# A change to a kernel

A Trainium2 kernel in raw Bass. Each change is traced through the code before it is run; then its result is given, and at the end why.

## The inputs

From the reference program:

~~~python
kernel_name = 'mk_gnn_preln_d2_gnn_r32_10fe89'
~~~

The reference program's inputs, by name, type and shape:

~~~text
x: float32 [50000, 128]
src: int32 [50000]
dst: int32 [50000]
edge_attr_64: float32 [50000, 64]
L0_gnn_Wq: float32 [128, 128]
L0_gnn_bq: float32 [128]
L0_gnn_Wk: float32 [128, 128]
L0_gnn_bk: float32 [128]
L0_gnn_Wv: float32 [128, 128]
L0_gnn_bv: float32 [128]
L0_gnn_Wskip: float32 [128, 128]
L0_gnn_bskip: float32 [128]
L1_gnn_W_kernel: float32 [128, 256]
L1_gnn_W_bias: float32 [256]
L1_gnn_We_kernel: float32 [64, 128]
L1_gnn_We_bias: float32 [128]
~~~

## The kernel

This version passes the check below. Parts that the changes do not touch are left out, as marked.

~~~python
from contextlib import ExitStack
import numpy as np
import concourse.bass as bass
from concourse import mybir
from concourse.alu_op_type import AluOpType as ALU
F32 = mybir.dt.float32
BF16 = mybir.dt.bfloat16
I32 = mybir.dt.int32
ACT = mybir.ActivationFunctionType
AX_X = mybir.AxisListType.X
N, D, E, HEADS, DE = 50000, 128, 50000, 4, 64
CH = D // HEADS
NODES = 100
TILES = N // NODES
WIN = 128
B = 10
BATCHES = TILES // B
PAIRS = B // 2
BH = B * HEADS
FIRST = PAIRS - 1
EPS = 1e-5
BIG = 3.0e38
SCALE = 1.0 / float(np.sqrt(CH))
ROWS = 125
EROWS = E // ROWS
TG = TILES // ROWS
RSQRT_BITS = float(0x5F3759DF)
NEWTON = 3
N_IDX, N_SEG, N_STAT, N_TILE, N_MID, N_FIN = 4, 3, 4 + 3 * NEWTON, 3 * PAIRS, 4, 4 * PAIRS
N_OUT = 3 * PAIRS
STAT_STEPS = N_STAT + 1
T_DVE = (STAT_STEPS + 8, STAT_STEPS + 6)
T_ACT = (3, 2)
T_PE = (2, 2)
C_DVE = (STAT_STEPS + 16, STAT_STEPS + 4)
C_ACT = (4, 2)
C_PE = (5, 2)
NEVER = 2.0 * TILES
class Batch:
    def __init__(self, off, i=None):
        self.off, self.i = off, i
    def plus(self, n):
        return Batch(self.off + n, self.i)
# ... lines 44 to 49 left out
    def count(self, per, n):
        return self.off * per + n if self.known else self.i * (2 * per) + (self.off * per + n)
    def half(self, per, n):
        return (self.off // 2) * per + n if self.known else self.i * per + ((self.off // 2) * per + n)
def wait(eng, sem, value):
    if isinstance(value, int) and value <= 0:
        return
    eng.wait_ge(sem, value)
def pairs_ahead(k, j):
    return k.plus(j // PAIRS), j % PAIRS
def exists(k):
    return not k.known or 0 <= k.off < BATCHES
def steps(eng, body, first, last):
    inner = first + 3
    rounds = (last - 2 - inner) // 2
    for n in range(first, inner):
        body(Batch(n))
    with eng.Fori(0, rounds) as i:
        for n in (inner, inner + 1):
            body(Batch(n, i))
    for n in range(inner + 2 * rounds, last + 1):
        body(Batch(n))
def build(nc, x, edges, ea, Wq, bq, Wk, bk, Wv, bv, Ws, bs, W1, b1, We, be, out):
    x1 = nc.dram_tensor("x1_rows", (N, D), F32, kind="Internal").ap()
    starts_dram = nc.dram_tensor("window_starts", (2 * TG, ROWS), I32, kind="Internal").ap()
    with ExitStack() as ctx:
        def sb(name, shape, dt=F32):
            return ctx.enter_context(nc.sbuf_tensor("sb_" + name, shape, dt))
        def bank(name):
            return ctx.enter_context(nc.psum_tensor("ps_" + name, [128, 512], F32))
        def sem(name):
            return ctx.enter_context(nc.semaphore(name))
# ... lines 82 to 87 left out
        w0 = sb("w0", [128, 4, D])
# ... lines 89 to 100 left out
        cmp1 = sb("cmp1", [ROWS, TG, EROWS])
# ... lines 102 to 115 left out
        unsorted = sb("unsorted", [1, 3])
        tile_no = sb("tile_no", [1, TILES])
        zeros = sb("zeros", [1, TILES])
        run_len = sb("run_len", [1, TILES])
        is_long = sb("is_long", [1, TILES])
        later = sb("later", [1, TILES])
        later_min = sb("later_min", [1, TILES])
        chunk_lo = sb("chunk_lo", [1, TILES])
        chunk_hi = sb("chunk_hi", [1, TILES])
        long_count_f = sb("long_count_f", [1, 1])
# ... lines 126 to 162 left out
        shift = sb("shift", [128, 2, 2 * B])
        hn = sb("hn", [NODES, 2, 2, D])
        hs = sb("hs", [128, 2, 2, D])
        hT = sb("hT", [128, 2, 2, 2, 128])
        qkv = sb("qkv", [128, 2, B, 3 * D])
        prod = sb("prod", [128, 2, D])
        alpha = sb("alpha", [128, 2, 128])
# ... lines 170 to 183 left out
        ps_hT, ps_qkv = banks[0:2], banks[2:4]
# ... lines 185 to 200 left out
        list_step = sem("list_step")
# ... lines 202 to 258 left out
        L0, L1 = Layer(0), Layer(1)
# ... lines 260 to 288 left out
        def _(sp):
# ... lines 290 to 316 left out
            def windows(k):
                p = k.par
                wait(sp, L0.idx, k.plus(-2).count(N_IDX, 2))
                sp.wait_ge(starts_in, 16)
                for t in range(B):
                    start = sp.value_load(starts[0:1, bass.ds(k.count(B, t), 1)], min_val=0, max_val=E - WIN)
                    sp.dma_start(rows_i[t:t + 1, p, :],
                                 edges[bass.ds(start, WIN), :].rearrange("(o e) two -> o (e two)", o=1)
                                 ).then_inc(L0.win[p], 16)
            def features(k):
                p = k.par
                wait(sp, L1.agg, k.plus(-2).count(B, B))
                sp.wait_ge(starts_in, 16)
                for t in range(B):
                    start = sp.value_load(starts[0:1, bass.ds(k.count(B, t), 1)], min_val=0, max_val=E - WIN)
                    sp.dma_start(eaw[:, p, t, 0:DE], ea[bass.ds(start, WIN), :]).then_inc(L1.ea[p], 16)
            def nodes(L, k, table, part):
                p = k.par
                first, last = ((0, 2 * FIRST), (2 * FIRST, B))[part]
                wait(sp, L.tile, k.plus(-2).count(N_TILE, 3 * last // 2))
                rows = table[bass.ds(k.count(B * NODES, first * NODES), (last - first) * NODES), :]
                sp.dma_start(xn[:, p, first:last, :], rows.rearrange("(t n) d -> n t d", n=NODES)
                             ).then_inc(L.xn[part][p], 16)
# ... lines 340 to 344 left out
            def step(L, table, to, done, per, k):
                if exists(k.plus(1)):
                    nodes(L, k.plus(1), table, 1)
                    if L is L1:
                        features(k.plus(1))
                if L is L0 and exists(k.plus(3)):
                    windows(k.plus(3))
                if exists(k.plus(2)):
                    nodes(L, k.plus(2), table, 0)
                if exists(k.plus(-1)):
                    store(L, k.plus(-1), to, done, per)
            windows(Batch(0))
            for part in (0, 1):
                nodes(L0, Batch(0), x, part)
            nodes(L0, Batch(1), x, 0)
            windows(Batch(1))
            windows(Batch(2))
            steps(sp, lambda k: step(L0, x, x1, L0.fin, N_FIN, k), 0, BATCHES)
            def long_rows(L, S, table):
                def before(i, tile, n):
                    sp.wait_ge(S.dve_tile, i * T_DVE[S.n])
                    sp.sem_inc(S.go, 1)
                    sp.dma_start(xn[:, 0, 0, :], table[bass.ds(tile * NODES, NODES), :]).then_inc(S.rows, 16)
                return before
# ... lines 369 to 445 left out
        def _(dve):
# ... lines 447 to 499 left out
            dve.wait_ge(bias_step, 3)
            dve.tensor_tensor(bres[:, 1, :], bres[:, 0, :], bpart[:, 1, :], ALU.subtract).then_inc(bias_step, 1)
            dve.wait_ge(bias_step, 4)
            dve.tensor_copy(bpart[:, 2, :], bres[:, 1, :]).then_inc(bias_step, 1)
# ... lines 504 to 506 left out
            def list_long_tiles():
                lo = starts[0:1, TILES:2 * TILES]
                hi = starts[0:1, TILES + 1:2 * TILES + 1]
                dve.wait_ge(starts_in, 16)
                dve.tensor_tensor(run_len[:], hi, starts[0:1, 0:TILES], ALU.subtract)
                dve.tensor_scalar(chunk_lo[:], lo, 1.0 / ROWS, -1.0, ALU.mult, ALU.add)
                dve.tensor_scalar(chunk_hi[:], hi, 1.0 / ROWS, 2.0, ALU.mult, ALU.add)
                dve.wait_ge(falls_summed, 1)
                dve.tensor_scalar(unsorted[:, 0:1], ps_mT[0:1, 0:1], 1.0, None, ALU.min).then_inc(list_step, 1)
                dve.wait_ge(list_step, 4)
                dve.tensor_scalar(unsorted[:, 1:2], unsorted[:, 0:1], -1.0, 1.0, ALU.mult, ALU.add)
                dve.tensor_scalar(unsorted[:, 2:3], unsorted[:, 0:1], float(EROWS), None, ALU.mult)
                dve.tensor_scalar(is_long[:], run_len[:], float(WIN), unsorted[:, 0:1], ALU.is_gt, ALU.max
                                  ).then_inc(list_step, 1)
                dve.wait_ge(list_step, 5)
                dve.tensor_scalar(first_chunk[:], chunk_lo[:], 0.0, unsorted[:, 1:2], ALU.max, ALU.mult)
                dve.tensor_scalar(end_chunk[:], chunk_hi[:], unsorted[:, 2:3], float(EROWS), ALU.max, ALU.min
                                  ).then_inc(list_step, 1)
                dve.tensor_reduce(long_count_f[:], is_long[:], AX_X, ALU.add).then_inc(list_step, 1)
                dve.tensor_scalar(later[:], is_long[:], -NEVER, NEVER, ALU.mult, ALU.add).then_inc(list_step, 1)
                dve.wait_ge(list_step, 8)
                dve.tensor_copy(long_count[:], long_count_f[:]).then_inc(list_step, 1)
                dve.tensor_tensor(later[:], later[:], tile_no[:], ALU.add).then_inc(list_step, 1)
                dve.wait_ge(list_step, 10)
                dve.tensor_tensor_scan(later_min[:, ::-1], zeros[:, ::-1], later[:, ::-1], 2 * NEVER,
                                       ALU.add, ALU.min).then_inc(list_step, 1)
                dve.wait_ge(list_step, 11)
                dve.tensor_scalar(next_long[:], later_min[:], float(TILES - 1), None, ALU.min).then_inc(list_step, 1)
            def idx_rows(k):
                p = k.par
                dve.wait_ge(L0.win[p], k.half(16 * B, 16 * B))
                wait(dve, L0.turned_idx, k.plus(-2).count(1, 1))
                wait(dve, L0.spread, k.plus(-2).count(1, 1))
                pairs = rows_i[:, p, :].rearrange("b (e two) -> b e two", two=2)
                dve.tensor_copy(rows_f[:, p, 0, :], pairs[:, :, 0]).then_inc(L0.idx, 1)
                dve.tensor_scalar(rows_f[:, p, 1, :], pairs[:, :, 1], n0tab[:, bass.ds(k.count(1, 0), 1)], None,
                                  ALU.subtract).then_inc(L0.idx, 1)
            def idx_cols(k):
                dve.wait_ge(L0.turned_idx, k.count(1, 1))
                cols = bass.ds(k.count(B, 0), B)
                dve.tensor_copy(src_all[:, cols], ps_misc[:, 0:B]).then_inc(L0.idx, 1)
                dve.tensor_copy(drel_all[:, cols], ps_misc[:, B:2 * B]).then_inc(L0.idx, 1)
            def gather_cols(L, k):
                dve.wait_ge(L0.idx, k.count(N_IDX, 3))
                wait(dve, L.gat[k.par], k.half(16 * B, 0))
                dve.tensor_scalar(src_idx[:, k.par, :], src_all[:, bass.ds(k.count(B, 0), B)], 0, None, ALU.add
                                  ).then_inc(L.cols, 1)
            def segment_mask(k):
                p = k.par
                dve.wait_ge(L0.spread, k.count(1, 1))
                wait(dve, L0.seg, k.plus(-1).count(N_SEG, N_SEG))
                dve.tensor_copy(drep[:], ps_misc[0:BH, 0:WIN]).then_inc(L0.seg, 1)
                dve.wait_ge(L0.seg, k.count(N_SEG, 1))
                dve.tensor_tensor(dne[:], drep[:, 1:WIN], drep[:, 0:WIN - 1], ALU.not_equal).then_inc(L0.seg, 1)
                dve.wait_ge(L0.seg, k.count(N_SEG, 2))
                dve.tensor_scalar(segm[:, p, 1:WIN], dne[:], -BIG, None, ALU.mult).then_inc(L0.seg, 1)
            def members(L, k, first, last, used):
                p, tiles = k.par, last - first
                dve.wait_ge(L0.idx, k.count(N_IDX, 4))
                wait(dve, L.agg, used)
                dve.tensor_tensor(member[:, p, first:last, :],
                                  drel_all[:, bass.ds(k.count(B, first), tiles)].unsqueeze(2)
                                  .to_broadcast([128, tiles, NODES]),
                                  iota[:].unsqueeze(1).to_broadcast([128, tiles, NODES]), ALU.is_equal
                                  ).then_inc(L.member, 1)
            def source_stats(L, k):
                p = k.par
                dve.wait_ge(L.gat[p], k.half(16 * B, 16 * B))
                wait(dve, L.stat, k.plus(-2).count(N_STAT, 1))
                for t in range(B):
                    ins = dve.bn_stats(st[:, p, B + t, :], xs[:, p, t, :])
                ins.then_inc(L.bn, 1)
            def node_stats(L, k, part):
                p = k.par
                first, last = ((0, 2 * FIRST), (2 * FIRST, B))[part]
                dve.wait_ge(L.xn[part][p], k.half(16, 16))
                if part == 0:
                    wait(dve, L.stat, k.plus(-2).count(N_STAT, 1))
                for t in range(first, last):
                    ins = dve.bn_stats(st[0:NODES, p, t, :], xn[:, p, t, :])
                if part == 1:
                    ins.then_inc(L.bn, 1)
# ... lines 589 to 612 left out
            def stat_step(L, k, n):
                if n == 0:
                    dve.wait_ge(L.bn, k.count(2, 2))
                    wait(dve, L.shift, k.plus(-1).count(1, 1))
                else:
                    dve.wait_ge(L.stat, k.count(N_STAT, n))
                if n == N_STAT - 1:
                    wait(dve, L.relu, k.plus(-2).count(2 * B, 2 * B))
                stat_math(n, k.par, slice(0, 2 * B)).then_inc(L.shift if n == N_STAT else L.stat, 1)
            def all_stats(L, k):
                source_stats(L, k)
                node_stats(L, k, 0)
                node_stats(L, k, 1)
                for n in range(N_STAT + 1):
                    stat_step(L, k, n)
# ... lines 628 to 636 left out
            def below_max(k):
                p = k.par
                dve.wait_ge(L0.maxT, k.count(1, 1))
                wait(dve, L0.exp, k.plus(-1).count(1, 1))
                dve.tensor_tensor(dl[:], alpha[:, p, 0:BH], ps_misc[:, 0:BH], ALU.subtract).then_inc(L0.mid, 1)
            def weigh(k):
                p = k.par
                dve.wait_ge(L0.exp, k.count(1, 1))
                wait(dve, L0.agg, k.plus(-2).count(PAIRS, PAIRS))
                split = dict(h=HEADS)
                dve.tensor_tensor(vw[:, p, :, 0:D].rearrange("e t (h c) -> e t h c", **split),
                                  qkv[:, p, :, 2 * D:3 * D].rearrange("e t (h c) -> e t h c", **split),
                                  vw[:, p, :, D:D + HEADS].unsqueeze(3).to_broadcast([128, B, HEADS, CH]),
                                  ALU.mult).then_inc(L0.mid, 1)
            def pair_scores(k, j):
                p = k.par
                dve.wait_ge(L0.dv, k.count(PAIRS, j + 1))
                dve.wait_ge(L0.qkv_sb, k.count(B, 2 * j + 2))
                wait(dve, L0.tile, k.count(N_TILE, 3 * j))
                t2 = slice(2 * j, 2 * j + 2)
                dve.tensor_tensor(prod[:], ps_dv[:, 2 * D:4 * D].rearrange("e (t c) -> e t c", t=2),
                                  qkv[:, p, t2, D:2 * D], ALU.mult).then_inc(L0.tile, 1)
                if j == 0:
                    wait(dve, L0.fin, k.plus(-2).count(N_FIN, N_FIN))
                dve.tensor_tensor(xsk[:, p, t2, :], xn[:, p, t2, :],
                                  ps_dv[0:NODES, 0:2 * D].rearrange("e (t c) -> e t c", t=2), ALU.add
                                  ).then_inc(L0.tile, 1)
                dve.wait_ge(L0.tile, k.count(N_TILE, 3 * j + 1))
                if j == 0:
                    wait(dve, L0.mid, k.plus(-2).count(N_MID, 3))
                dve.tensor_reduce(alpha[:, p, 2 * HEADS * j:2 * HEADS * (j + 1)],
                                  prod[:].rearrange("e t (h c) -> e (t h) c", h=HEADS), AX_X, ALU.add
                                  ).then_inc(L0.tile, 1)
            def out_step(k, j, n):
                p = k.par
                t2 = slice(2 * j, 2 * j + 2)
                a = ps_pair[j % 2][0:NODES, 0:2 * (D + 4)].rearrange("n (t c) -> n t c", t=2)
                if n == 0:
                    dve.wait_ge(L0.agg, k.count(PAIRS, j + 1))
                wait(dve, L0.fin, k.count(N_FIN, 4 * j + n))
                if n == 0:
                    dve.tensor_scalar(den[:], a[:, :, D:D + HEADS], 1e-16, None, ALU.add).then_inc(L0.fin, 1)
                elif n == 1:
                    dve.reciprocal(rden[:], den[:]).then_inc(L0.fin, 1)
                elif n == 2:
                    dve.tensor_tensor(att[:].rearrange("n t (h c) -> n t h c", h=HEADS),
                                      a[:, :, 0:D].rearrange("n t (h c) -> n t h c", h=HEADS),
                                      rden[:].unsqueeze(3).to_broadcast([NODES, 2, HEADS, CH]), ALU.mult
                                      ).then_inc(L0.fin, 1)
                else:
                    if j == 0:
                        wait(dve, L0.stored[p], k.half(16, 0))
                        dve.wait_ge(L0.tile, k.count(N_TILE, N_TILE))
                    dve.tensor_tensor(xo[:, p, t2, :], att[:], xsk[:, p, t2, :], ALU.add).then_inc(L0.fin, 1)
            def step0(k):
                this, prev, nxt, nxt2 = (exists(k.plus(n)) for n in (0, -1, 1, 2))
                def out_and_stats(j, first):
                    for n in range(4):
                        if prev:
                            out_step(k.plus(-1), j, n)
                        if nxt and first is not None and first + n <= N_STAT:
                            stat_step(L0, k.plus(1), first + n)
                if this:
                    segment_mask(k)
                if nxt2:
                    idx_rows(k.plus(2))
                if prev:
                    pair_scores(k.plus(-1), PAIRS - 1)
                if nxt2:
                    idx_cols(k.plus(2))
                    gather_cols(L0, k.plus(2))
                if nxt:
                    node_stats(L0, k.plus(1), 0)
                if prev:
                    segment_max(k.plus(-1))
                if nxt:
                    node_stats(L0, k.plus(1), 1)
                    stat_step(L0, k.plus(1), 0)
                if this:
                    pair_scores(k, 0)
                if nxt:
                    stat_step(L0, k.plus(1), 1)
                if prev:
                    below_max(k.plus(-1))
                if nxt:
                    for n in (2, 3):
                        stat_step(L0, k.plus(1), n)
                if prev:
                    weigh(k.plus(-1))
                if nxt:
                    stat_step(L0, k.plus(1), 4)
                if this:
                    pair_scores(k, 1)
                out_and_stats(0, 5)
                for n in range(9, STAT_STEPS):
                    if nxt:
                        stat_step(L0, k.plus(1), n)
                    if this and n == 10:
                        pair_scores(k, 2)
                out_and_stats(1, None)
                out_and_stats(2, None)
                if this:
                    pair_scores(k, 3)
                if nxt:
                    members(L0, k.plus(1), 0, 6, k.plus(-1).count(PAIRS, 3))
                out_and_stats(3, None)
                out_and_stats(4, None)
                if nxt:
                    members(L0, k.plus(1), 6, B, k.plus(-1).count(PAIRS, PAIRS))
                if nxt2:
                    source_stats(L0, k.plus(2))
            for n in range(2):
                idx_rows(Batch(n))
                idx_cols(Batch(n))
                gather_cols(L0, Batch(n))
            list_long_tiles()
            members(L0, Batch(0), 0, 6, 0)
            members(L0, Batch(0), 6, B, 0)
            all_stats(L0, Batch(0))
            source_stats(L0, Batch(1))
            steps(dve, step0, 0, BATCHES)
            def sum_step(k, j, n):
                p, q = k.par, (k.par * PAIRS + j) % 2
                t2 = slice(2 * j, 2 * j + 2)
                a = ps_self[q][0:NODES, 0:2 * D].rearrange("n (t c) -> n t c", t=2)
                m = ps_msg[q][0:NODES, 0:2 * (D + 4)].rearrange("n (t c) -> n t c", t=2)
                if n == 0:
                    dve.wait_ge(L1.qkv, k.count(B, 2 * j + 2))
                    wait(dve, L1.tile, k.count(N_OUT, 3 * j))
                    dve.tensor_tensor(yself[:], xn[:, p, t2, :], a, ALU.add).then_inc(L1.tile, 1)
                elif n == 1:
                    dve.tensor_scalar(deg[:], m[:, :, D:D + 1], 1.0, None, ALU.max).then_inc(L1.tile, 1)
                else:
                    dve.wait_ge(L1.tile, k.count(N_OUT, 3 * j + 2))
                    if j == 0:
                        wait(dve, L1.stored[p], k.half(16, 0))
                    for t in range(2):
                        ins = dve.scalar_tensor_tensor(xo[:, p, 2 * j + t, :], m[:, t, 0:D], deg[:, t, :],
                                                       yself[:, t, :], ALU.mult, ALU.add)
                    ins.then_inc(L1.tile, 1)
# ... lines 777 to 805 left out
                def before(i, tile, n):
                    base = i * T_DVE[S.n]
                    dve.wait_ge(S.rows, i * 16)
                    dve.bn_stats(st[0:NODES, 0, 0, :], xn[:, 0, 0, :]).then_inc(S.dve_tile, 1)
                    for m in range(STAT_STEPS):
                        dve.wait_ge(S.dve_tile, base + (1 + m))
                        stat_math(m, 0, slice(0, 1)).then_inc(S.dve_tile, 1)
                    dve.memset(acc[:], 0.0).then_inc(S.dve_tile, 1)
                    dve.memset(run_max[:], -BIG).then_inc(S.dve_tile, 1)
                    dve.wait_ge(S.pe_tile, i * T_PE[S.n] + 2)
                    if S is S0:
                        ins = dve.tensor_tensor(xsk[:, 0, 0, :], xn[:, 0, 0, :], ps_dv[0:NODES, 0:D], ALU.add)
                    else:
                        ins = dve.tensor_tensor(yself[:, 0, :], xn[:, 0, 0, :], ps_self[0][0:NODES, 0:D], ALU.add)
                    ins.then_inc(S.dve_tile, 1)
# ... lines 821 to 913 left out
        def _(act):
            def relu_pair(L, k, j, freed_sem, freed):
                p, q = k.par, (k.par * PAIRS + j) % 2
                if j == 0:
                    act.wait_ge(L.shift, k.count(1, 1))
                wait(act, freed_sem, freed)
                for t in range(2):
                    n = 2 * j + t
                    nc.scalar.activation(hn[:, q, t, :], xn[:, p, n, :], ACT.Relu,
                                         scale=rstd[0:NODES, p, n:n + 1], bias=shift[0:NODES, p, n:n + 1]
                                         ).then_inc(L.relu, 1)
                    nc.scalar.activation(hs[:, q, t, :], xs[:, p, n, :], ACT.Relu,
                                         scale=rstd[:, p, B + n:B + n + 1], bias=shift[:, p, B + n:B + n + 1]
                                         ).then_inc(L.relu, 1)
            def copy_hT(k, j):
                q = (k.par * PAIRS + j) % 2
                act.wait_ge(L0.hT, k.count(PAIRS, j + 1))
                wait(act, L0.dv, k.count(PAIRS, j - 1))
                src = ps_hT[q][:, :].rearrange("c (t s n) -> c t s n", t=2, s=2)
                nc.scalar.copy(hT[:, q, :, 0, 0:NODES], src[:, :, 0, 0:NODES])
                nc.scalar.copy(hT[:, q, :, 1, :], src[:, :, 1, :]).then_inc(L0.hT_sb, 1)
            def copy_qkv(k, j):
                p = k.par
                for t in range(2 * j, 2 * j + 2):
                    act.wait_ge(L0.qkv, k.count(B, t + 1))
                    if t == 0:
                        wait(act, L0.mid, k.plus(-2).count(N_MID, 4))
                    nc.scalar.copy(qkv[:, p, t, :], ps_qkv[t % 2][:, 0:3 * D]).then_inc(L0.qkv_sb, 1)
            def copy_memberT(k, g):
                t, n = 4 * g, min(4, B - 4 * g)
                act.wait_ge(L0.mT, k.count(3, g + 1))
                if g == 0:
                    wait(act, L0.dv, k.plus(-2).count(PAIRS, PAIRS))
                nc.scalar.copy(memberT[:, k.par, t:t + n, :],
                               ps_mT[0:NODES, 0:n * WIN].rearrange("n (t e) -> n t e", e=WIN)).then_inc(L0.mT_sb, 1)
            def exps(k):
                p = k.par
                act.wait_ge(L0.mid, k.count(N_MID, 3))
                wait(act, L0.agg, k.plus(-2).count(PAIRS, PAIRS))
                nc.scalar.activation(vw[:, p, :, D:D + HEADS], dl[:].rearrange("e (t h) -> e t h", h=HEADS),
                                     ACT.Exp, scale=SCALE).then_inc(L0.exp, 1)
            def step0(k):
                this, prev = exists(k), exists(k.plus(-1))
                for j in range(PAIRS):
                    ahead, a = pairs_ahead(k, j + 2)
                    if exists(ahead) and (this or a >= 2):
                        relu_pair(L0, ahead, a, L0.hT, ahead.count(PAIRS, a - 1))
                    ahead, a = pairs_ahead(k, j + 1)
                    if exists(ahead) and (this or a >= 1):
                        copy_hT(ahead, a)
                    if this and j == 0:
                        copy_memberT(k, 1)
                    if this:
                        copy_qkv(k, j)
                    if this and j == 0:
                        copy_memberT(k, 2)
                    if prev and j == 1:
                        exps(k.plus(-1))
                if exists(k.plus(1)):
                    copy_memberT(k.plus(1), 0)
# ... lines 974 to 995 left out
                def before(i, tile, n):
                    act.wait_ge(S.dve_tile, i * T_DVE[S.n] + (1 + STAT_STEPS))
                    nc.scalar.activation(hn[:, 0, 0, :], xn[:, 0, 0, :], ACT.Relu, scale=rstd[0:NODES, 0, 0:1],
                                         bias=shift[0:NODES, 0, 0:1]).then_inc(S.act_tile, 1)
                    act.wait_ge(S.pe_tile, i * T_PE[S.n] + 1)
                    nc.scalar.copy(hT[:, 0, 0, 0, 0:NODES], ps_hT[0][:, 0:NODES]).then_inc(S.act_tile, 1)
                    if S is S0:
                        act.wait_ge(S.pe_tile, i * T_PE[0] + 2)
                        nc.scalar.copy(qkv[0:NODES, 0, 0, 0:D], ps_qkv[0][0:NODES, 0:D]).then_inc(S.act_tile, 1)
# ... lines 1005 to 1034 left out
        def _(pe):
# ... lines 1036 to 1040 left out
            nc.tensor.transpose(ps_misc[0:2 * TG, 0:ROWS], st_f[:], ident[0:ROWS, 0:ROWS]).then_inc(starts_turned, 1)
            pe.wait_ge(list_step, 3)
            nc.tensor.matmul(ps_mT[0:1, 0:1], falls_any[:], ones[0:ROWS, 0:1], start=True, stop=True
                             ).then_inc(falls_summed, 1)
# ... lines 1045 to 1049 left out
            def turn_idx(k):
                p = k.par
                pe.wait_ge(L0.idx, k.count(N_IDX, 2))
                wait(pe, L0.idx, k.plus(-1).count(N_IDX, N_IDX))
                wait(pe, L0.seg, k.plus(-2).count(N_SEG, 1))
                wait(pe, L0.mid, k.plus(-4).count(N_MID, 3))
                pe.sem_inc(L0.small_turn, 1)
                nc.tensor.transpose(ps_misc[:, 0:B], rows_f[:, p, 0, :], ident[0:B, 0:B])
                nc.tensor.transpose(ps_misc[:, B:2 * B], rows_f[:, p, 1, :], ident[0:B, 0:B]
                                    ).then_inc(L0.turned_idx, 1)
            def spread_rows(k):
                wait(pe, L0.fin, k.plus(-2).count(N_FIN, 4 * 3 + 3))
                wait(pe, L0.mid, k.plus(-2).count(N_MID, 3))
                pe.wait_ge(L0.idx, k.plus(1).count(N_IDX, N_IDX) if exists(k.plus(1)) else
                           k.count(N_IDX, N_IDX))
                nc.tensor.matmul(ps_misc[0:BH, 0:WIN], rep[:], rows_f[:, k.par, 1, :], start=True, stop=True
                                 ).then_inc(L0.spread, 1)
            def turn_members(k, g):
                p, t = k.par, 4 * g
                if g < 2:
                    pe.wait_ge(L0.member, k.count(2, g + 1))
                wait(pe, L0.mT_sb, k.count(3, g))
                for n in range(min(4, B - t)):
                    last = nc.tensor.transpose(ps_mT[0:NODES, n * WIN:(n + 1) * WIN], member[:, p, t + n, :], ident[:])
                last.then_inc(L0.mT, 1)
            def turn_h(k, j):
                q = (k.par * PAIRS + j) % 2
                pe.wait_ge(L0.relu, k.count(2 * B, 4 * j + 4))
                wait(pe, L0.hT_sb, k.count(PAIRS, j - 1))
                out4 = ps_hT[q][:, :].rearrange("c (t s n) -> c t s n", t=2, s=2)
                for t in range(2):
                    nc.tensor.transpose(out4[:, t, 0, 0:NODES], hn[:, q, t, :], ident[0:NODES, 0:NODES])
                    last = nc.tensor.transpose(out4[:, t, 1, :], hs[:, q, t, :], ident[:])
                last.then_inc(L0.hT, 1)
            def project(k, j):
                q = (k.par * PAIRS + j) % 2
                pe.wait_ge(L0.hT_sb, k.count(PAIRS, j + 1))
                for t in range(2):
                    n = 2 * j + t
                    wait(pe, L0.qkv_sb, k.count(B, n - 1))
                    nc.tensor.matmul(ps_qkv[n % 2][:, 0:D], hT[:, q, t, 0, :], w0[:, 0, :], start=True, stop=False)
                    nc.tensor.matmul(ps_qkv[n % 2][:, 0:D], ones_b[:], bsplit[:, 0:D], start=False, stop=True)
                    kv = ps_qkv[n % 2][:, D:3 * D]
                    nc.tensor.matmul(kv, hT[:, q, t, 1, :], w0[:, 1:3, :].rearrange("c j n -> c (j n)"),
                                     start=True, stop=False)
                    nc.tensor.matmul(kv, ones_b[:], bsplit[:, D:3 * D], start=False, stop=True
                                     ).then_inc(L0.qkv, 1)
            def skip_and_qe(k, j):
                p, q = k.par, (k.par * PAIRS + j) % 2
                pe.wait_ge(L0.qkv_sb, k.count(B, 2 * j + 2))
                if j == 0:
                    pe.wait_ge(L0.mT_sb, k.count(3, 3))
                    wait(pe, L0.tile, k.plus(-1).count(N_TILE, N_TILE))
                else:
                    pe.wait_ge(L0.tile, k.count(N_TILE, 3 * j - 1))
                for t in range(2):
                    sk = ps_dv[:, t * D:(t + 1) * D]
                    nc.tensor.matmul(sk, hT[:, q, t, 0, :], w0[:, 3, :], start=True, stop=False)
                    nc.tensor.matmul(sk, ones_b[:], bsplit[:, 3 * D:4 * D], start=False, stop=True)
                for t in range(2):
                    last = nc.tensor.matmul(ps_dv[:, (2 + t) * D:(3 + t) * D], memberT[:, p, 2 * j + t, :],
                                            qkv[0:NODES, p, 2 * j + t, 0:D], start=True, stop=True)
                last.then_inc(L0.dv, 1)
            def turn_alpha(k):
                if not exists(k.plus(1)):
                    wait(pe, L0.fin, k.plus(-1).count(N_FIN, 4 * 3 + 3))
                pe.wait_ge(L0.tile, k.count(N_TILE, N_TILE))
                pe.wait_ge(L0.seg, k.plus(1).count(N_SEG, 1) if exists(k.plus(1)) else
                           k.count(N_SEG, 1))
                if exists(k.plus(3)):
                    pe.wait_ge(L0.idx, k.plus(3).count(N_IDX, N_IDX))
                nc.tensor.transpose(ps_misc[:, 0:WIN], alpha[:, k.par, :], ident[:]).then_inc(L0.aT, 1)
            def turn_max(k):
                pe.wait_ge(L0.mid, k.count(N_MID, 2))
                pe.sem_inc(L0.small_turn, 1)
                nc.tensor.transpose(ps_misc[:, 0:BH], smax[:], ident[0:BH, 0:BH]).then_inc(L0.maxT, 1)
            def aggregate(k, j):
                p = k.par
                pe.wait_ge(L0.mid, k.count(N_MID, 4))
                wait(pe, L0.fin, k.count(N_FIN, 4 * j - 5 if j > 1 else -1))
                for t in range(2):
                    last = nc.tensor.matmul(ps_pair[j % 2][0:NODES, t * (D + 4):(t + 1) * (D + 4)],
                                            member[:, p, 2 * j + t, :], vw[:, p, 2 * j + t, :],
                                            start=True, stop=True)
                last.then_inc(L0.agg, 1)
            def step0(k):
                this, prev = exists(k), exists(k.plus(-1))
                if this:
                    spread_rows(k)
                for j in range(PAIRS):
                    behind, a = pairs_ahead(k, j - 1)
                    if exists(behind) and (this or j == 0):
                        skip_and_qe(behind, a)
                    if this and j == 0 and exists(k.plus(2)):
                        turn_idx(k.plus(2))
                    ahead, a = pairs_ahead(k, j + 1)
                    if this and exists(ahead):
                        turn_h(ahead, a)
                    if this and j == 0:
                        turn_members(k, 1)
                    if this:
                        project(k, j)
                    if this and j == 0:
                        turn_members(k, 2)
                    if prev:
                        if j == 0:
                            turn_alpha(k.plus(-1))
                        if j == 1:
                            turn_max(k.plus(-1))
                        for n in ((), (), (0,), (1, 2), (3, 4))[j]:
                            aggregate(k.plus(-1), n)
                if exists(k.plus(1)):
                    turn_members(k.plus(1), 0)
            for n in range(2):
                turn_idx(Batch(n))
            turn_h(Batch(0), 0)
            turn_members(Batch(0), 0)
            steps(pe, step0, 0, BATCHES)
            def turn_and_sum(k, t):
                p, q = k.par, (k.par * PAIRS + t // 2) % 2
                pe.wait_ge(L1.relu, k.count(2 * B, 2 * t + 2))
                if t == 0:
                    pe.wait_ge(L1.member, k.count(1, 1))
                    pe.wait_ge(L1.ea[p], k.half(16 * B, 16 * B))
                wait(pe, L1.hT_sb, k.count(B, t - 1))
                ps = ps_t1[t % 2]
                nc.tensor.transpose(ps[:, 0:NODES], hn[:, q, t % 2, :], ident[0:NODES, 0:NODES])
# ... lines 1177 to 1198 left out
                def before(i, tile, n):
                    pe.wait_ge(S.act_tile, i * T_ACT[S.n] + 1)
                    nc.tensor.transpose(ps_hT[0][:, 0:NODES], hn[:, 0, 0, :], ident[0:NODES, 0:NODES]
                                        ).then_inc(S.pe_tile, 1)
                    pe.wait_ge(S.act_tile, i * T_ACT[S.n] + 2)
                    rows = hT[:, 0, 0, 0, 0:NODES]
                    if S is S0:
                        targets = ((ps_qkv[0], w0[:, 0, :], 0), (ps_dv, w0[:, 3, :], 3 * D))
                    else:
                        targets = ((ps_self[0], w1[:, 0:D], 4 * D),)
                    for to, w, b in targets:
                        nc.tensor.matmul(to[0:NODES, 0:D], rows, w, start=True, stop=False)
                        last = nc.tensor.matmul(to[0:NODES, 0:D], ones_b[:, 0:NODES], bsplit[:, b:b + D],
                                                start=False, stop=True)
                    last.then_inc(S.pe_tile, 1)
# ... lines 1214 to 1255 left out
_ORDER = ["x", "edges", "edge_attr_64", "L0_gnn_Wq", "L0_gnn_bq", "L0_gnn_Wk", "L0_gnn_bk", "L0_gnn_Wv", "L0_gnn_bv",
          "L0_gnn_Wskip", "L0_gnn_bskip", "L1_gnn_W_kernel", "L1_gnn_W_bias", "L1_gnn_We_kernel", "L1_gnn_We_bias"]
def kernel(**inputs):
# ... lines 1259 to 1264 left out
    args = [nc.dram_tensor(n, a.shape, mybir.dt.from_np(a.dtype), kind="ExternalInput").ap() for n, a in ins.items()]
    out = nc.dram_tensor("out_rows", (N, D), F32, kind="ExternalOutput").ap()
# ... lines 1267 to 1270 left out
~~~

## The check

Each version is built for the chip and then run in the instruction-level simulator with its race detector on. The run must end, and the outputs must be finite and agree with the reference within bounds. A version can fail by a data race, a semaphore race, a deadlock, NaN or inf, wrong values, a read of memory that it has not written, or a refusal by the build. The simulator fills memory that was never written with NaN and refuses most reads of bytes that still belong to an earlier tile. The race detector takes semaphore waits and drains, with what follows from them, as order. Queue order serves between TensorE's matmuls and transposes, except in the row-tile case below; on another engine it does not order a compute instruction's write after an earlier compute instruction's read, whatever the distance. It also counts as data races, when nothing orders them, two engines on one PSUM bank and 32-partition quadrant, reads included; two matmuls from different row tiles of one tiling mode into one bank and quadrant; and two Pool instructions in which different Q7 cores both read or both write the same 16 partitions, the cores being counted from each operand's start partition. A wait on an engine's compute instruction covers its earlier compute instructions. Most reads of SBUF or PSUM bytes last written under another tensor's name are refused, padding included.

## Change 1, to the kernel above

~~~diff
--- before.py
+++ after.py
@@ -116,9 +116,8 @@
         unsorted = sb("unsorted", [1, 3])
         tile_no = sb("tile_no", [1, TILES])
         zeros = sb("zeros", [1, TILES])
-        run_len = sb("run_len", [1, TILES])
-        is_long = sb("is_long", [1, TILES])
-        later = sb("later", [1, TILES])
+        cmp1_row = cmp1[0:1, :, :].rearrange("o g r -> o (g r)")
+        run_len, is_long, later = (cmp1_row[:, n * TILES:(n + 1) * TILES] for n in range(3))
         later_min = sb("later_min", [1, TILES])
         chunk_lo = sb("chunk_lo", [1, TILES])
         chunk_hi = sb("chunk_hi", [1, TILES])
@@ -163,7 +162,7 @@
         shift = sb("shift", [128, 2, 2 * B])
         hn = sb("hn", [NODES, 2, 2, D])
         hs = sb("hs", [128, 2, 2, D])
-        hT = sb("hT", [128, 2, 2, 2, 128])
+        hT = sb("hT", [128, PAIRS, 2, 2, 128])
         qkv = sb("qkv", [128, 2, B, 3 * D])
         prod = sb("prod", [128, 2, D])
         alpha = sb("alpha", [128, 2, 128])
@@ -347,8 +346,8 @@
                     nodes(L, k.plus(1), table, 1)
                     if L is L1:
                         features(k.plus(1))
-                if L is L0 and exists(k.plus(3)):
-                    windows(k.plus(3))
+                if L is L0 and exists(k.plus(4)):
+                    windows(k.plus(4))
                 if exists(k.plus(2)):
                     nodes(L, k.plus(2), table, 0)
                 if exists(k.plus(-1)):
@@ -356,9 +355,10 @@
             windows(Batch(0))
             for part in (0, 1):
                 nodes(L0, Batch(0), x, part)
+            windows(Batch(1))
             nodes(L0, Batch(1), x, 0)
-            windows(Batch(1))
             windows(Batch(2))
+            windows(Batch(3))
             steps(sp, lambda k: step(L0, x, x1, L0.fin, N_FIN, k), 0, BATCHES)
             def long_rows(L, S, table):
                 def before(i, tile, n):
@@ -508,7 +508,7 @@
                 lo = starts[0:1, TILES:2 * TILES]
                 hi = starts[0:1, TILES + 1:2 * TILES + 1]
                 dve.wait_ge(starts_in, 16)
-                dve.tensor_tensor(run_len[:], hi, starts[0:1, 0:TILES], ALU.subtract)
+                dve.tensor_tensor(run_len, hi, starts[0:1, 0:TILES], ALU.subtract)
                 dve.tensor_scalar(chunk_lo[:], lo, 1.0 / ROWS, -1.0, ALU.mult, ALU.add)
                 dve.tensor_scalar(chunk_hi[:], hi, 1.0 / ROWS, 2.0, ALU.mult, ALU.add)
                 dve.wait_ge(falls_summed, 1)
@@ -516,17 +516,17 @@
                 dve.wait_ge(list_step, 4)
                 dve.tensor_scalar(unsorted[:, 1:2], unsorted[:, 0:1], -1.0, 1.0, ALU.mult, ALU.add)
                 dve.tensor_scalar(unsorted[:, 2:3], unsorted[:, 0:1], float(EROWS), None, ALU.mult)
-                dve.tensor_scalar(is_long[:], run_len[:], float(WIN), unsorted[:, 0:1], ALU.is_gt, ALU.max
+                dve.tensor_scalar(is_long, run_len, float(WIN), unsorted[:, 0:1], ALU.is_gt, ALU.max
                                   ).then_inc(list_step, 1)
                 dve.wait_ge(list_step, 5)
                 dve.tensor_scalar(first_chunk[:], chunk_lo[:], 0.0, unsorted[:, 1:2], ALU.max, ALU.mult)
                 dve.tensor_scalar(end_chunk[:], chunk_hi[:], unsorted[:, 2:3], float(EROWS), ALU.max, ALU.min
                                   ).then_inc(list_step, 1)
-                dve.tensor_reduce(long_count_f[:], is_long[:], AX_X, ALU.add).then_inc(list_step, 1)
-                dve.tensor_scalar(later[:], is_long[:], -NEVER, NEVER, ALU.mult, ALU.add).then_inc(list_step, 1)
+                dve.tensor_reduce(long_count_f[:], is_long, AX_X, ALU.add).then_inc(list_step, 1)
+                dve.tensor_scalar(later, is_long, -NEVER, NEVER, ALU.mult, ALU.add).then_inc(list_step, 1)
                 dve.wait_ge(list_step, 8)
                 dve.tensor_copy(long_count[:], long_count_f[:]).then_inc(list_step, 1)
-                dve.tensor_tensor(later[:], later[:], tile_no[:], ALU.add).then_inc(list_step, 1)
+                dve.tensor_tensor(later, later, tile_no[:], ALU.add).then_inc(list_step, 1)
                 dve.wait_ge(list_step, 10)
                 dve.tensor_tensor_scan(later_min[:, ::-1], zeros[:, ::-1], later[:, ::-1], 2 * NEVER,
                                        ALU.add, ALU.min).then_inc(list_step, 1)
@@ -689,22 +689,15 @@
                         dve.wait_ge(L0.tile, k.count(N_TILE, N_TILE))
                     dve.tensor_tensor(xo[:, p, t2, :], att[:], xsk[:, p, t2, :], ALU.add).then_inc(L0.fin, 1)
             def step0(k):
-                this, prev, nxt, nxt2 = (exists(k.plus(n)) for n in (0, -1, 1, 2))
+                this, prev, nxt, nxt2, nxt3 = (exists(k.plus(n)) for n in (0, -1, 1, 2, 3))
                 def out_and_stats(j, first):
                     for n in range(4):
                         if prev:
                             out_step(k.plus(-1), j, n)
                         if nxt and first is not None and first + n <= N_STAT:
                             stat_step(L0, k.plus(1), first + n)
-                if this:
-                    segment_mask(k)
-                if nxt2:
-                    idx_rows(k.plus(2))
                 if prev:
                     pair_scores(k.plus(-1), PAIRS - 1)
-                if nxt2:
-                    idx_cols(k.plus(2))
-                    gather_cols(L0, k.plus(2))
                 if nxt:
                     node_stats(L0, k.plus(1), 0)
                 if prev:
@@ -715,31 +708,37 @@
                 if this:
                     pair_scores(k, 0)
                 if nxt:
-                    stat_step(L0, k.plus(1), 1)
+                    for n in (1, 2, 3):
+                        stat_step(L0, k.plus(1), n)
                 if prev:
                     below_max(k.plus(-1))
                 if nxt:
-                    for n in (2, 3):
+                    for n in (4, 5, 6, 7):
                         stat_step(L0, k.plus(1), n)
                 if prev:
                     weigh(k.plus(-1))
                 if nxt:
-                    stat_step(L0, k.plus(1), 4)
+                    for n in (8, 9):
+                        stat_step(L0, k.plus(1), n)
                 if this:
                     pair_scores(k, 1)
-                out_and_stats(0, 5)
-                for n in range(9, STAT_STEPS):
-                    if nxt:
-                        stat_step(L0, k.plus(1), n)
-                    if this and n == 10:
-                        pair_scores(k, 2)
+                out_and_stats(0, 10)
+                if nxt:
+                    segment_mask(k.plus(1))
+                if nxt3:
+                    idx_rows(k.plus(3))
+                if nxt3:
+                    idx_cols(k.plus(3))
+                    gather_cols(L0, k.plus(3))
                 out_and_stats(1, None)
+                if this:
+                    pair_scores(k, 2)
                 out_and_stats(2, None)
-                if this:
-                    pair_scores(k, 3)
                 if nxt:
                     members(L0, k.plus(1), 0, 6, k.plus(-1).count(PAIRS, 3))
                 out_and_stats(3, None)
+                if this:
+                    pair_scores(k, 3)
                 out_and_stats(4, None)
                 if nxt:
                     members(L0, k.plus(1), 6, B, k.plus(-1).count(PAIRS, PAIRS))
@@ -749,10 +748,14 @@
                 idx_rows(Batch(n))
                 idx_cols(Batch(n))
                 gather_cols(L0, Batch(n))
+            segment_mask(Batch(0))
+            idx_rows(Batch(2))
+            idx_cols(Batch(2))
             list_long_tiles()
             members(L0, Batch(0), 0, 6, 0)
             members(L0, Batch(0), 6, B, 0)
             all_stats(L0, Batch(0))
+            gather_cols(L0, Batch(2))
             source_stats(L0, Batch(1))
             steps(dve, step0, 0, BATCHES)
             def sum_step(k, j, n):
@@ -928,10 +931,10 @@
             def copy_hT(k, j):
                 q = (k.par * PAIRS + j) % 2
                 act.wait_ge(L0.hT, k.count(PAIRS, j + 1))
-                wait(act, L0.dv, k.count(PAIRS, j - 1))
+                wait(act, L0.dv, k.plus(-1).count(PAIRS, j + 1))
                 src = ps_hT[q][:, :].rearrange("c (t s n) -> c t s n", t=2, s=2)
-                nc.scalar.copy(hT[:, q, :, 0, 0:NODES], src[:, :, 0, 0:NODES])
-                nc.scalar.copy(hT[:, q, :, 1, :], src[:, :, 1, :]).then_inc(L0.hT_sb, 1)
+                nc.scalar.copy(hT[:, j, :, 0, 0:NODES], src[:, :, 0, 0:NODES])
+                nc.scalar.copy(hT[:, j, :, 1, :], src[:, :, 1, :]).then_inc(L0.hT_sb, 1)
             def copy_qkv(k, j):
                 p = k.par
                 for t in range(2 * j, 2 * j + 2):
@@ -955,14 +958,14 @@
             def step0(k):
                 this, prev = exists(k), exists(k.plus(-1))
                 for j in range(PAIRS):
-                    ahead, a = pairs_ahead(k, j + 2)
-                    if exists(ahead) and (this or a >= 2):
-                        relu_pair(L0, ahead, a, L0.hT, ahead.count(PAIRS, a - 1))
                     ahead, a = pairs_ahead(k, j + 1)
                     if exists(ahead) and (this or a >= 1):
                         copy_hT(ahead, a)
                     if this and j == 0:
                         copy_memberT(k, 1)
+                    ahead, a = pairs_ahead(k, j + 2)
+                    if exists(ahead) and (this or a >= 2):
+                        relu_pair(L0, ahead, a, L0.hT, ahead.count(PAIRS, a - 1))
                     if this:
                         copy_qkv(k, j)
                     if this and j == 0:
@@ -1050,18 +1053,17 @@
             def turn_idx(k):
                 p = k.par
                 pe.wait_ge(L0.idx, k.count(N_IDX, 2))
-                wait(pe, L0.idx, k.plus(-1).count(N_IDX, N_IDX))
+                if k.known and k.off < 3:
+                    wait(pe, L0.idx, k.plus(-1).count(N_IDX, N_IDX))
                 wait(pe, L0.seg, k.plus(-2).count(N_SEG, 1))
-                wait(pe, L0.mid, k.plus(-4).count(N_MID, 3))
                 pe.sem_inc(L0.small_turn, 1)
                 nc.tensor.transpose(ps_misc[:, 0:B], rows_f[:, p, 0, :], ident[0:B, 0:B])
                 nc.tensor.transpose(ps_misc[:, B:2 * B], rows_f[:, p, 1, :], ident[0:B, 0:B]
                                     ).then_inc(L0.turned_idx, 1)
             def spread_rows(k):
-                wait(pe, L0.fin, k.plus(-2).count(N_FIN, 4 * 3 + 3))
                 wait(pe, L0.mid, k.plus(-2).count(N_MID, 3))
-                pe.wait_ge(L0.idx, k.plus(1).count(N_IDX, N_IDX) if exists(k.plus(1)) else
-                           k.count(N_IDX, N_IDX))
+                if k.known and k.off < 2:
+                    pe.wait_ge(L0.idx, k.plus(1).count(N_IDX, N_IDX))
                 nc.tensor.matmul(ps_misc[0:BH, 0:WIN], rep[:], rows_f[:, k.par, 1, :], start=True, stop=True
                                  ).then_inc(L0.spread, 1)
             def turn_members(k, g):
@@ -1082,20 +1084,19 @@
                     last = nc.tensor.transpose(out4[:, t, 1, :], hs[:, q, t, :], ident[:])
                 last.then_inc(L0.hT, 1)
             def project(k, j):
-                q = (k.par * PAIRS + j) % 2
                 pe.wait_ge(L0.hT_sb, k.count(PAIRS, j + 1))
                 for t in range(2):
                     n = 2 * j + t
                     wait(pe, L0.qkv_sb, k.count(B, n - 1))
-                    nc.tensor.matmul(ps_qkv[n % 2][:, 0:D], hT[:, q, t, 0, :], w0[:, 0, :], start=True, stop=False)
+                    nc.tensor.matmul(ps_qkv[n % 2][:, 0:D], hT[:, j, t, 0, :], w0[:, 0, :], start=True, stop=False)
                     nc.tensor.matmul(ps_qkv[n % 2][:, 0:D], ones_b[:], bsplit[:, 0:D], start=False, stop=True)
                     kv = ps_qkv[n % 2][:, D:3 * D]
-                    nc.tensor.matmul(kv, hT[:, q, t, 1, :], w0[:, 1:3, :].rearrange("c j n -> c (j n)"),
+                    nc.tensor.matmul(kv, hT[:, j, t, 1, :], w0[:, 1:3, :].rearrange("c j n -> c (j n)"),
                                      start=True, stop=False)
                     nc.tensor.matmul(kv, ones_b[:], bsplit[:, D:3 * D], start=False, stop=True
                                      ).then_inc(L0.qkv, 1)
             def skip_and_qe(k, j):
-                p, q = k.par, (k.par * PAIRS + j) % 2
+                p = k.par
                 pe.wait_ge(L0.qkv_sb, k.count(B, 2 * j + 2))
                 if j == 0:
                     pe.wait_ge(L0.mT_sb, k.count(3, 3))
@@ -1104,20 +1105,19 @@
                     pe.wait_ge(L0.tile, k.count(N_TILE, 3 * j - 1))
                 for t in range(2):
                     sk = ps_dv[:, t * D:(t + 1) * D]
-                    nc.tensor.matmul(sk, hT[:, q, t, 0, :], w0[:, 3, :], start=True, stop=False)
+                    nc.tensor.matmul(sk, hT[:, j, t, 0, :], w0[:, 3, :], start=True, stop=False)
                     nc.tensor.matmul(sk, ones_b[:], bsplit[:, 3 * D:4 * D], start=False, stop=True)
                 for t in range(2):
                     last = nc.tensor.matmul(ps_dv[:, (2 + t) * D:(3 + t) * D], memberT[:, p, 2 * j + t, :],
                                             qkv[0:NODES, p, 2 * j + t, 0:D], start=True, stop=True)
                 last.then_inc(L0.dv, 1)
             def turn_alpha(k):
+                wait(pe, L0.fin, k.plus(-1).count(N_FIN, 4 * 3 + 3))
+                pe.wait_ge(L0.tile, k.count(N_TILE, N_TILE))
+                if k.known and k.off == 0:
+                    pe.wait_ge(L0.idx, k.plus(3).count(N_IDX, N_IDX))
                 if not exists(k.plus(1)):
-                    wait(pe, L0.fin, k.plus(-1).count(N_FIN, 4 * 3 + 3))
-                pe.wait_ge(L0.tile, k.count(N_TILE, N_TILE))
-                pe.wait_ge(L0.seg, k.plus(1).count(N_SEG, 1) if exists(k.plus(1)) else
-                           k.count(N_SEG, 1))
-                if exists(k.plus(3)):
-                    pe.wait_ge(L0.idx, k.plus(3).count(N_IDX, N_IDX))
+                    wait(pe, L0.seg, k.count(N_SEG, 1))
                 nc.tensor.transpose(ps_misc[:, 0:WIN], alpha[:, k.par, :], ident[:]).then_inc(L0.aT, 1)
             def turn_max(k):
                 pe.wait_ge(L0.mid, k.count(N_MID, 2))
@@ -1126,6 +1126,10 @@
             def aggregate(k, j):
                 p = k.par
                 pe.wait_ge(L0.mid, k.count(N_MID, 4))
+                if j == 1 and exists(k.plus(4)):
+                    pe.wait_ge(L0.idx, k.plus(4).count(N_IDX, N_IDX))
+                elif j == 1 and exists(k.plus(2)):
+                    pe.wait_ge(L0.seg, k.plus(2).count(N_SEG, 1))
                 wait(pe, L0.fin, k.count(N_FIN, 4 * j - 5 if j > 1 else -1))
                 for t in range(2):
                     last = nc.tensor.matmul(ps_pair[j % 2][0:NODES, t * (D + 4):(t + 1) * (D + 4)],
@@ -1134,34 +1138,36 @@
                 last.then_inc(L0.agg, 1)
             def step0(k):
                 this, prev = exists(k), exists(k.plus(-1))
-                if this:
-                    spread_rows(k)
                 for j in range(PAIRS):
-                    behind, a = pairs_ahead(k, j - 1)
-                    if exists(behind) and (this or j == 0):
-                        skip_and_qe(behind, a)
-                    if this and j == 0 and exists(k.plus(2)):
-                        turn_idx(k.plus(2))
                     ahead, a = pairs_ahead(k, j + 1)
                     if this and exists(ahead):
                         turn_h(ahead, a)
                     if this and j == 0:
                         turn_members(k, 1)
+                    if prev:
+                        for n in ((), (), (0,), (1, 2), (3, 4))[j]:
+                            aggregate(k.plus(-1), n)
+                    behind, a = pairs_ahead(k, j - 1)
+                    if exists(behind) and (this or j == 0):
+                        skip_and_qe(behind, a)
+                    if j == 2 and exists(k.plus(1)):
+                        spread_rows(k.plus(1))
                     if this:
                         project(k, j)
                     if this and j == 0:
                         turn_members(k, 2)
-                    if prev:
-                        if j == 0:
-                            turn_alpha(k.plus(-1))
-                        if j == 1:
-                            turn_max(k.plus(-1))
-                        for n in ((), (), (0,), (1, 2), (3, 4))[j]:
-                            aggregate(k.plus(-1), n)
+                    if j == 2 and exists(k.plus(3)):
+                        turn_idx(k.plus(3))
+                    if prev and j == 0:
+                        turn_alpha(k.plus(-1))
+                    if prev and j == 1:
+                        turn_max(k.plus(-1))
                 if exists(k.plus(1)):
                     turn_members(k.plus(1), 0)
             for n in range(2):
                 turn_idx(Batch(n))
+            spread_rows(Batch(0))
+            turn_idx(Batch(2))
             turn_h(Batch(0), 0)
             turn_members(Batch(0), 0)
             steps(pe, step0, 0, BATCHES)
~~~

### Trace

1. The hunks in order:
   - `run_len`, `is_long`, `later` become slices of `cmp1` row 0.
   - `hT` goes from 2 to `PAIRS` slots.
   - SP loads windows 4 ahead instead of 3, with `windows(Batch(3))` added to its prologue.
   - The `list_long_tiles` operands are renamed.
   - DVE `step0` moves `segment_mask` to k+1 and the idx/gather columns to k+3, shifts the stat steps, and extends the prologue.
   - ACT `copy_hT` takes slot j and a new `dv` wait, and runs before `relu_pair`.
   - PE changes the waits of `turn_idx`, `spread_rows`, `turn_alpha` and `aggregate`, indexes `hT` by j, and reorders the step and prologue.

2. The alias. TILES = 500, TG = 4, EROWS = 400, so a `cmp1` row has 1600 fp32 and the slices end at 1500. Each byte is written under the name `cmp1` before its read. The first write, `run_len`, follows `dve.wait_ge(starts_in, 16)`. The `cmp1` compares and their last reads are left out. If they feed `starts`, that DMA wait orders them. In-place `later` keeps its waits at 8 and 10, and the three ranges are disjoint.

3. Space. `hT` grows from 4096 to 10240 bytes, +6144; the three rows free 6000. The net is about +144 bytes. The full total cannot be formed from the printed lines.

4. `project` reads `hT[:, j, t, 0, :]`, 128 columns, while `copy_hT` writes only 0:100. Who fills 100:128 is left out. The old kernel had the same gap, so a fill must exist; whether it spans slots 2..4 depends on an unseen line.

5. `hT` reuse. `copy_hT(k,j)` waits `dv` for (k-1, j+1), which is `skip_and_qe(k-1,j)`, the last reader. `project(k-1,j)` is earlier on PE. For Batch(0) the value is at most 0 and is skipped. `copy_hT(k,4)`, ACT j=3, needs `skip(k-1,4)`, PE j=0 of the same step. Closed.

6. Prologue values. DVE brings idx to 8. PE `turn_idx(0)` waits 2; `turn_idx(1)` waits 6 and 4; `spread_rows(0)` waits 8, so both column copies out of `ps_misc` are done. DVE `segment_mask(0)` waits spread 1. `idx_rows(2)` waits turned 1 and spread 1 and makes idx 10. `turn_idx(2)` waits 10, 8 and seg 1. `idx_cols(2)` waits turned 3 and makes idx 12. SP `windows(2)` waits idx 2 and `windows(3)` waits 6. No cycle. Is `rep` ready for the earlier `spread_rows(0)`? Its writer and PE's setup waits are left out.

7. Step 0. `spread(1)` waits idx 12. DVE `segment_mask(1)` takes seg to 4 with its `drep` copy, `idx_rows(3)` idx to 14, and `turn_idx(3)` waits 14 and seg 4. The dropped idx wait was for `idx_cols(2)`, already covered by `spread(1)` waiting 12.

8. Middle step k on `ps_misc`. The PE order is `turn_alpha(k-1)`, `turn_max(k-1)`, `spread(k+1)`, `turn_idx(k+3)`. `turn_alpha` waits tile(k-1)=15, made by `pair_scores(k-1,4)`, which DVE runs after `idx_cols(k+2)` and `segment_mask(k)`. `turn_max` waits mid 2, `spread` waits mid(k-1) 3 (`below_max`), and `turn_idx(k+3)` waits seg(k+1) 1 (the `drep` copy). Every read is awaited.

9. Does `ps_pair[1]` share the `ps_misc` bank? The old fin(…,15) wait suggests it. `aggregate(k-1,1)` now waits idx(k+3)=all, the last DVE read. `aggregate(k-1,3)` waits fin 7, and `turn_alpha(k)` waits fin(k-1) 15, which is `out_step` j=3, n=2. The removed fin wait in `spread` is replaced by `turn_alpha` earlier on PE. Closed even if shared. At the tail, `aggregate` of 46 and 47 waits seg of 48 and 49; 48 and 49 have no later spread, and mid 4 covers `turn_max`.

10. Cycles. `aggregate(k-1,0)` needs `weigh`, before `pair_scores(k,1)` on DVE. `exps(k-1)` follows `copy_qkv(k,1)`, fed by PE j=1. `idx_cols(k+3)` needs `turn_idx`, PE j=2, whose blockers `project(k,2)` and `skip(k,1)` need `copy_qkv(k,1)`, `copy_hT(k,2)` and tile(k) 2, all earlier. `pair_scores(k,2)` needs `skip(k,2)`, after aggregate 2 (fin 3, done). `aggregate(k-1,4)` needs fin 11 from `out_step` 2, which follows `pair_scores(k,2)`. `pair_scores(k,3)` needs `skip(k,3)`, after aggregate 4. `relu_pair(k,2)` after `copy_hT(k,1)` still precedes `turn_h(k,2)`. No cycle.

11. `rows_f` slot (k+3)%2: `idx_rows` waits turned(k+1) and spread(k+1), both issued by then. `segm` for k+1 overwrites that of k-1; the wait on seg(k+1) 2 covers `segment_max(k-1)`, earlier on DVE. `gather_cols(k+3)` waits gather(k+1) complete, already consumed by `source_stats(k+1)`.

12. Loop ends. `steps(…, 0, 50)`: inner 3, rounds 22, so Fori covers k = 3..46 with `exists` always true. DVE k+3 reaches 49, and PE `aggregate` with k-1 reaches 45+4 = 49. SP k+4 reaches 50: is `windows(Batch(50))` a fault? It waits idx of batch 48, 194, reached in DVE step 45. It reads `starts` columns 500..509, the `lo` half, written and used as `starts[0:1, TILES:2 * TILES]`. Those hold first-edge positions of tiles 0..9, expected small and inside 0..E-WIN. The DMA writes `rows_i[:, 0]` after `idx_rows(48)` read it and adds 160 to `win[0]` beyond 4000. No printed wait needs more than 4000, and nothing printed reads `rows_i[:, 0]` afterwards. It is a stray load, harmless unless an unseen line reuses those bytes.

13. `win[p]` itself: k+4 is issued only after `idx_rows(k+2)`, so no two batches of one parity fill one count. xn and store waits are unchanged; SP `nodes(k+2,0)` needs tile(k) 12, from `pair_scores(k,3)`, which depends on store(k-3).

14. Weighing: no printed line gives a race, cycle or stale read. The riskiest new access is the stray window 50, bounded by the valid `lo` columns and ordered by `wait(sp, L0.idx, k.plus(-2).count(N_IDX, 2))`. After it come the `ps_misc` schedule, closed by the new `aggregate` wait, and the unseen `rep`, `hT` fill and `cmp1` lines. A pass is forecast.

Verdict before the run: it passes the check (chance of passing: 71 in 100).

### Result

The version failed with a semaphore race.

~~~text
SemaphoreRace: The program ends on core 0 but no engine of the core is ordered after these semaphore increments. Wait for each on core 0 before the program ends (a plain Pool drain also waits for Pool's own DMAs):
  semaphore $117 L0_win_loaded0: SP (I-1369) (incremented it to 4016), SP (I-1389) (incremented it to 4032), SP (I-1409) (incremented it to 4048), 6 more, and last SP (I-1549) (incremented it to 4160)
~~~

## Trying a fix

Step 12 found the stray load but called it harmless. Batch 50 is even, and 25 even batches bring `L0.win[0]` to 4000; its ten increments run 4016 to 4160, and no wait covers them. Ending SP's loop at k = 44 lets `exists` drop it and keeps four-ahead loading.

~~~diff
--- before.py
+++ after.py
@@ -60,7 +60,7 @@
 def exists(k):
     return not k.known or 0 <= k.off < BATCHES
-def steps(eng, body, first, last):
+def steps(eng, body, first, last, tail=2):
     inner = first + 3
-    rounds = (last - 2 - inner) // 2
+    rounds = (last - tail - inner) // 2
     for n in range(first, inner):
         body(Batch(n))
@@ -360,5 +360,5 @@
             windows(Batch(2))
             windows(Batch(3))
-            steps(sp, lambda k: step(L0, x, x1, L0.fin, N_FIN, k), 0, BATCHES)
+            steps(sp, lambda k: step(L0, x, x1, L0.fin, N_FIN, k), 0, BATCHES, 4)
             def long_rows(L, S, table):
                 def before(i, tile, n):
~~~

With `tail` at 4, SP runs (50 - 4 - 3) // 2 = 21 rounds, k = 3 to 44, whose last window is batch 48. Step 45 loads 49, and step 46 finds batch 50 absent. Other calls keep 22 rounds and reach at most 49. The new cost is two more unrolled SP steps. The remaining risk is a second fault behind an end-of-program report, or wrong values; both look unlikely. Chance of passing: 87 in 100.

The patched version passed the check.

The run confirms that dropping batch 50's loads clears the fault and that no second one was hidden; the patched version was not run on a chip. The patch cures it and keeps loading four batches ahead, at the price of two more unrolled SP steps. "Other calls keep 22 rounds and reach at most 49" rests partly on calls in left-out lines; the printed DVE and PE calls bear it out for those two loops only.

## Why change 1 failed

The rule comes from the message: some engine must be ordered after each DMA's semaphore increment before the program ends. The last wait on `L0.win[0]` belongs to `idx_rows(48)`, before the stray loads. Earlier, the lookahead of 3 protected these lines: 46 + 3 = 49 is a real batch, though `exists` is always true for a symbolic k.

Harm on a chip is not settled: the loads go to `rows_i[:, 0]`, which no printed line reads later. The Trainium skill's DMA page wants a DMA semaphore at 0 at first use, and no printed line tells what an increment that lands late would meet.

The trace in hindsight. Step 12 went wrong, although it had reached the fault. It found `windows(Batch(50))` and noted that "No printed wait needs more than 4000", then closed the place with "It is a stray load, harmless unless an unseen line reuses those bytes". That assumed that only data bytes matter and that a DMA's increment nobody waits for is acceptable.

The printed code supplied both sides of the count: `.then_inc(L0.win[p], 16)` in `windows`, and `dve.wait_ge(L0.win[p], k.half(16 * B, 16 * B))` in `idx_rows`. The check names a semaphore race as a failure without defining it, but ten DMAs past the last wait deserved that question.

Step 14 repeated the error: it named window 50 as the riskiest access and closed it with `wait(sp, L0.idx, k.plus(-2).count(N_IDX, 2))`. That wait orders the issue of the loads, not their completion. The recounted arithmetic of step 12 holds.

To carry over. When a change lengthens a lookahead inside a `Fori` whose existence guard is always true for symbolic indices, add the new offset to the loop's last index, and check that some engine is ordered after every extra DMA's semaphore increment before the program ends, by a wait that covers it or, for Pool's own DMAs, by a plain Pool drain.
